# A change to a kernel

A Trainium2 kernel in raw Bass. Each change is traced through the code before it is run; then its result is given, and at the end why.

## The inputs

From the reference program:

~~~python
kernel_name = 'mk_early_fusion_d1_tok_img4096_r4_d1d05e'
~~~

The reference program's inputs, by name, type and shape:

~~~text
x: float32 [16, 128, 64, 2]
txt: float32 [16, 32, 1024]
L0_tok_log_dt: float32 [128]
L0_tok_B: float32 [128, 64, 2]
L0_tok_inv_A_real: float32 [128, 64]
L0_tok_A_imag: float32 [128, 64]
L0_attn_weight: float32 [1024, 1024]
L0_attn_mask: int32 [1024, 1024]
L0_ffn_gate: float32 [8, 16]
L0_ffn_kernel: float32 [1024, 1024]
L0_ffn_bias: float32 [1024]
L0_ffn_lora_A: float32 [16, 32, 1024]
L0_ffn_lora_B: float32 [16, 1024, 32]
L0_ffn_lora_A_shared: float32 [32, 1024]
L0_ffn_lora_B_shared: float32 [1024, 32]
~~~

## The kernel

This version passes the check below. Parts that the changes do not touch are left out, as marked.

~~~python
import math
from contextlib import ExitStack
import concourse.bass as bass
from concourse import mybir
def build_fusion_layer(
    nc: bass.Bass,
    x: bass.AP,
    txt: bass.AP,
    log_dt: bass.AP,
    B: bass.AP,
    inv_A_real: bass.AP,
    A_imag: bass.AP,
    attn_w: bass.AP,
    attn_mask: bass.AP,
    gate: bass.AP,
    ffn_w: bass.AP,
    bias: bass.AP,
    lora_A: bass.AP,
    lora_B: bass.AP,
    lora_A_shared: bass.AP,
    lora_B_shared: bass.AP,
    out: bass.AP,
):
    F32, F32R, I32 = mybir.dt.float32, mybir.dt.float32r, mybir.dt.int32
    ALU, ACT, AX = mybir.AluOpType, mybir.ActivationFunctionType, mybir.AxisListType
    P = 128
    CH, H, N, _ = x.shape
    _, TXT, D = txt.shape
    ROWS = H + TXT
    NB, NLORA = gate.shape
    RANK = lora_A.shape[1]
    KC = D // P
    HALF = D // 2
    GR = 32
    NT = CH * GR // P
    CPT = CH // NT
    HBLK = H // GR
    GROUPS = HBLK + 1
    STEP, NA = P, D // P
    NB0, NB1 = 8, 16
    HS = GR // NT
    NE = NB0 + NB1 + NA
    GP = P // RANK
    NG = NLORA // GP
    LR = 3 * RANK
    LK = LR + 1
    OPB = D // P
    EPS = 1e-5
    MAGIC = 1.5 * 2.0 ** 23
    TWO_PI = 6.283185
    PI_1, PI_2, PI_3 = 6.28125, 1.93500518798828125e-3, 3.0199157663e-7
    LN2_HI, LN2_LO = 0.693359375, -2.12194440e-4
    taps = nc.dram_tensor("taps", [H, CH, D], F32, kind="Internal").ap()
    mid = nc.dram_tensor("mid", [GROUPS, NT, P, D], F32, kind="Internal").ap()
    ctx = ExitStack()
    with ctx:
        def sem(name):
            return ctx.enter_context(nc.semaphore(name))
        KB = 1024
        base = 16512
        at = {"end": base}
        def place(name, shape, dt, offset):
            size = 4
            for n in shape[1:]:
                size *= n
            at["end"] = offset + size
            return nc.alloc_sbuf_tensor_at(name, shape, dt, offset=offset)
        def after(name, shape, dt):
            return place(name, shape, dt, (at["end"] + 31) // 32 * 32)
        W0 = base
        w1_hi = place("w1_hi", [P, KC, D], F32R, W0)
        w1_lo = after("w1_lo", [P, KC, D], F32R)
        b_hi = place("b_hi", [LK, NT, D], F32R, W0)
        b_lo = after("b_lo", [LK, NT, D], F32R)
        S0 = W0 + 64 * KB
        c_re = place("c_re", [P, H, CH], F32, S0)
        c_im = after("c_im", [P, H, CH], F32)
        modes = after("modes", [P, 6, H], F32)
        turn = after("turn", [P, GR, NE], F32)
        mag = after("mag", [P, GR, NE], F32)
        decay = after("decay", [P, GR, NE], F32)
        SN = 2 * NB0 + 2 * NB1 + 3 * NA
        wave = after("wave", [P, GR, SN], F32)
        fdec = after("fdec", [P, 2, GR, NA], F32)
        lead = after("lead", [P, 2, GR, NA], F32)
        lead2 = after("lead2", [P, 2, GR, NA], F32)
        right = [after(f"right{i}", [P, HS, STEP], F32) for i in range(2)]
        left = [after(f"left{i}", [P, HS, CH, NA], F32) for i in range(2)]
        ST = at["end"]
        rtmp = after("rtmp", [P, HS, STEP], F32)
        ltmp = after("ltmp", [P, HS, CH, NA], F32)
        SK = at["end"]
        kst = [after(f"kst{i}", [P, HS, STEP], F32) for i in range(2)]
        assert at["end"] <= S0 + 80 * KB, at["end"] - S0
        x_nat = place("x_nat", [P, CH, N, 2], F32, ST)
        x_dup = place("x_dup", [P, 2, CH, 2, N], F32, S0 + 31 * KB)
        modes_in = place("modes_in", [P, 6, 2, N], F32, S0 + 55 * KB)
        XW = N + 1
        par = place("par", [P, 24, XW], F32, SK)
        pint = after("pint", [P, XW], I32)
        b_nat = after("b_nat", [P, N, 2], F32)
        a_nat = place("a_nat", [P, NG, D], F32, S0)
        bl_by_o = place("bl_by_o", [P, NG, OPB, GP, RANK], F32, S0)
        bl_nat = after("bl_nat", [P, NLORA, OPB, RANK], F32)
        b_tr = after("b_tr", [P, NG, D], F32)
        g_mat = after("g_mat", [P, NG, NB * RANK], F32)
        as_nat = after("as_nat", [RANK, D], F32)
        bs_nat = after("bs_nat", [P, OPB, RANK], F32)
        g_sel = after("g_sel", [NLORA, NG, P], F32)
        g_col = after("g_col", [P, NG, NB], F32)
        gate_t = after("gate_t", [NLORA, NB], F32)
        assert at["end"] <= S0 + 64 * KB
        w2_hi = place("w2_hi", [P, KC, D], F32R, S0)
        w2_lo = after("w2_lo", [P, KC, D], F32R)
        w2_raw = place("w2_raw", [P, KC, D], F32, S0 + 32 * KB)
        b_full = place("b_full", [LK, NT, D], F32, S0 + 64 * KB)
        A0 = S0 + 80 * KB
        w_nat = [place(f"w_nat{i}", [P, D], F32, at_) for i, at_ in
                 enumerate((A0, A0 + 4 * KB, A0 + 8 * KB, S0 + 47 * KB))]
        m_nat = [place(f"m_nat{i}", [P, D], I32, at_) for i, at_ in
                 enumerate((A0 + 12 * KB, A0 + 16 * KB, A0 + 20 * KB, S0 + 51 * KB))]
        a_hi = place("a_hi", [P, KC, NT, LR], F32R, A0)
        a_lo = after("a_lo", [P, KC, NT, LR], F32R)
        h_t = [place("h_t0", [P, D], F32, A0 + 24 * KB)] + [after(f"h_t{i}", [P, D], F32) for i in (1, 2, 3)]
        d_t = after("d_t", [P, D], F32)
        d_hl = [after(f"d_hl{i}", [P, KC, 2, P], F32R) for i in range(2)]
        d_hi, d_lo = ([d[:, :, z, :] for d in d_hl] for z in range(2))
        ident = after("ident", [P, P], F32)
        blocks = after("blocks", [P, P], F32)
        msum = [after(f"msum{i}", [P, D // 32], F32) for i in range(2)]
        etab = after("etab", [P, 2, NE], F32)
        half_pi = after("half_pi", [P, 2], F32)
        stat = after("stat", [P, 2, 6], F32)
        mv = after("mv", [P, 2], F32)
        sc = after("sc", [P, 8], F32)
        assert at["end"] <= 229368, at["end"]
        etab_i = place("etab_i", [P, 2, NE], I32, SK + 7 * KB + 512)
        rank_id = place("rank_id", [P, RANK], F32, S0 + 63 * KB)
        own_rows = place("own_rows", [LR, P], F32, W0 + 32 * KB)
        ax_f = after("ax_f", [LR, P], F32)
        ax_g = after("ax_g", [LR, P], F32)
        ax_hi = [after(f"ax_hi{i}", [LK, P], F32R) for i in range(2)]
        ax_lo = [after(f"ax_lo{i}", [LK, P], F32R) for i in range(2)]
        def banks(name, n):
            return ctx.enter_context(nc.psum_tensor(name, [P, n * HALF], F32))
        acc = [banks(f"acc{i}", 2) for i in range(2)]
        tp = [banks(f"tp{i}", 1) for i in range(2)]
        side = [banks(f"side{i}", 1) for i in range(2)]
        dup_ok = sem("dup_ok")
        bl_ok = sem("bl_ok")
        const_ok = sem("const_ok")
        par_in = sem("par_in")
        x_in = sem("x_in")
        w_in = [sem(f"w_in{i}") for i in range(4)]
        h_in = [sem(f"h_in{i}") for i in range(4)]
        h_out = [sem(f"h_out{i}") for i in range(4)]
        own = sem("own")
# ... lines 158 to 161 left out
        turn1_ok, sin1_ok = sem("turn1_ok"), sem("sin1_ok")
        modes_ok, msum_ok = sem("modes_ok"), sem("msum_ok")
        bs_ok, mask_ok = sem("bs_ok"), sem("mask_ok")
        acc_free = sem("acc_free")
        tp_full = sem("tp_full")
        hi_ok = sem("hi_ok")
        lo_ok = sem("lo_ok")
        var_ok, sd_ok = sem("var_ok"), sem("sd_ok")
        d_ok = sem("d_ok")
        gemm_ok = sem("gemm_ok")
        tab_ok, wave_ok = sem("tab_ok"), sem("wave_ok")
        lead_ok, ltmp_ok = sem("lead_ok"), sem("ltmp_ok")
        rmul_ok, lmul_ok = sem("rmul_ok"), sem("lmul_ok")
        r_ok, l_ok = sem("r_ok"), sem("l_ok")
        k_ok, k_ev = sem("k_ok"), sem("k_ev")
        k_out = [sem(f"k_out{i}") for i in range(4)]
        gate_in = sem("gate_in")
        la_in, lb_in = sem("la_in"), sem("lb_in")
        sel_ok, col_ok, g_ok = sem("sel_ok"), sem("col_ok"), sem("g_ok")
        a_ps, a_hi_ok, a_lo_ok = sem("a_ps"), sem("a_hi_ok"), sem("a_lo_ok")
        bt_ps, bt_ev = sem("bt_ps"), sem("bt_ev")
        bm_ps, bm_ev = sem("bm_ps"), sem("bm_ev")
        w2_in, w2_hi_ok, w2_lo_ok = sem("w2_in"), sem("w2_hi_ok"), sem("w2_lo_ok")
        rows_ok = sem("rows_ok")
        b_hi_ok, b_lo_ok = sem("b_hi_ok"), sem("b_lo_ok")
        ax_ps, ax_f_ok, ax_hi_ok, ax_lo_ok = sem("ax_ps"), sem("ax_f_ok"), sem("ax_hi_ok"), sem("ax_lo_ok")
        WU = KC
        UNITS = ["w0", "w1", "t0", "w2", "w3", "t1", "w4", "w5", "w6", "w7"]
        def tile_unit(t):
            return UNITS.index(f"t{t}") if isinstance(t, int) and t < 2 else WU + t
        def weight_unit(i):
            return UNITS.index(f"w{i}")
        G1 = GROUPS * NT
        KU = 10
        def h_count(phase, m):
            if phase == 1:
                return 64 * m + 16
            return 64 * HBLK + 32 + 16 * m
        block = ctx.enter_context(nc.Block())
        @block.sync
        def _(sp):
            def load_w(i):
                sp.dma_start(m_nat[i % 4][:, :], attn_mask[i * P:(i + 1) * P, :]).then_inc(w_in[i % 4], 16)
                sp.dma_start(w_nat[i % 4][:, :], attn_w[i * P:(i + 1) * P, :]).then_inc(w_in[i % 4], 16)
            def load_text(s):
                sp.dma_start(h_t[s][:, :], txt[CPT * s:CPT * (s + 1), :, :].rearrange("c t d -> (c t) d"))\
                  .then_inc(h_in[s], 16)
            sp.dma_start(par[:, 0, 0:N], A_imag).then_inc(par_in, 16)
            sp.dma_start(par[:, 1, 0:N], inv_A_real).then_inc(par_in, 16)
            sp.dma_start(par[:, 1, N:XW], log_dt.rearrange("(h o) -> h o", o=1)).then_inc(par_in, 16)
            sp.dma_start(b_nat[:, :, :], B).then_inc(par_in, 16)
            load_w(0)
            load_w(1)
            load_text(0)
            load_w(2)
            load_w(3)
            sp.dma_start(x_nat[:, :, :, :], x.rearrange("c h n z -> h c n z")).then_inc(x_in, 16)
            load_text(1)
            for i in range(4, KC):
                sp.wait_ge(msum_ok, i - 3)
                sp.wait_ge(tp_full, 2 * weight_unit(i - 4) + 2)
                load_w(i)
            load_text(2)
            load_text(3)
            def store_taps(m, s):
                sp.wait_ge(k_ev, KU + 2 * (NT * m + s) + 2)
                sp.dma_start(taps[bass.ds(GR * m + HS * s, HS), :, :].rearrange("h c (a b) -> (c a) h b", b=STEP),
                             kst[s % 2][:, :, :]).then_inc(k_out[s], 16)
            def store_mid(m, s):
                sp.wait_ge(acc_free, NT * m + s + 1)
                sp.dma_start(mid[bass.ds(m, 1), s, :, :].rearrange("o p d -> (o p) d"), h_t[s][:, :])\
                  .then_inc(h_out[s], 16)
            def load_block(m, s):
                sp.wait_ge(h_out[s], 16 * (m + 1))
                for c in range(CPT):
                    sp.dma_start(h_t[s][c * GR:(c + 1) * GR, :],
                                 taps[bass.ds(GR * m, GR), CPT * s + c, :]).then_inc(h_in[s], 16)
            def load_mid(g, slot, s):
                sp.dma_start(h_t[s][:, :], mid[bass.ds(slot, 1), s, :, :].rearrange("o p d -> (o p) d"))\
                  .then_inc(h_in[s], 16)
            def block_io(m, lora):
                first = isinstance(m, int) and m == 0
                if first:
                    store_mid(m, 0)
                store_taps(m, 0)
                if first:
                    store_mid(m, 1)
                if not first:
# ... lines 250 to 275 left out
            block_io(HBLK - 1, True)
            last = HBLK
            store_mid(last, 0)
            store_mid(last, 1)
            sp.wait_ge(h_out[0], 16 * GROUPS)
            load_mid(0, 1, 0)
            sp.wait_ge(bm_ev, 4)
            sp.dma_start(w2_raw[:, :, :], ffn_w.rearrange("(k p) n -> p k n", p=P)).then_inc(w2_in, 16)
            for s in range(2, NT):
                store_mid(last, s)
                sp.wait_ge(h_out[s - 1], 16 * GROUPS)
                load_mid(0, 1, s - 1)
            sp.wait_ge(h_out[NT - 1], 16 * GROUPS)
            load_mid(0, 1, NT - 1)
            def store_out(g, s):
                sp.wait_ge(acc_free, G1 + NT * g + s + 1)
                for c in range(CPT):
                    sp.dma_start(out[CPT * s + c, bass.ds(GR * g, GR), :], h_t[s][c * GR:(c + 1) * GR, :])\
                      .then_inc(h_out[s], 16)
            def next_in(g, slot, s):
                sp.wait_ge(h_out[s], 16 * GROUPS + 64 * (g + 1))
                load_mid(g + 1, slot, s)
            def group_io(g, slot):
                for s in range(NT):
                    store_out(g, s)
                    if s:
                        next_in(g, slot, s - 1)
                next_in(g, slot, NT - 1)
            with sp.Fori(0, HBLK - 1) as g:
                group_io(g, g + 2)
# ... lines 306 to 310 left out
        def exp_parts(e, then, fused, src, w, k, r, p, two_k):
            then(e.tensor_scalar(k, src, 1.0 / math.log(2.0), MAGIC, ALU.mult, ALU.add))
            then(e.tensor_scalar(k, k, MAGIC, None, ALU.subtract))
            fused(r, k, -LN2_HI, src, ALU.mult, ALU.add, w)
            fused(r, k, -LN2_LO, r, ALU.mult, ALU.add, w)
            then(e.tensor_scalar(p, r, 1.0 / math.factorial(7), None, ALU.mult))
            for n in range(6, 0, -1):
                fused(p, p, 1.0 / math.factorial(n), r, ALU.add, ALU.mult, w)
            then(e.tensor_scalar(two_k, k, 127.0, 2.0 ** 23, ALU.add, ALU.mult))
        def over_e(ap, n):
            return ap.unsqueeze(2).to_broadcast([P, GR, n])
        def over_h(ap, n):
            return ap.unsqueeze(1).to_broadcast([P, GR, n])
        def raw_turns(e, m):
            for j, e0, n in ((0, 0, NB0), (1, NB0, NB1), (2, NB0 + NB1, NA)):
                ins = e.tensor_tensor(turn[:, :, e0:e0 + n], over_e(modes[:, j, bass.ds(GR * m, GR)], n),
                                      over_h(etab[:, 0, e0:e0 + n], n), ALU.mult)
            return ins
        def exponents(e, m):
            return e.tensor_tensor(decay[:, :, :], over_e(modes[:, 3, bass.ds(GR * m, GR)], NE),
                                   over_h(etab[:, 1, :], NE), ALU.mult)
        @block.gpsimd
        def _(pool):
            n_own = [0]
            def then(ins):
                n_own[0] += 1
                ins.then_inc(own_pool, 1)
                pool.wait_ge(own_pool, n_own[0])
            nc.gpsimd.memset(blocks[:, :], 0.0).then_inc(own_pool, 1)
            nc.gpsimd.memset(half_pi[:, 0:1], math.pi / 2)
# ... lines 341 to 351 left out
            G = nc.gpsimd
            A = lambda j: par[:, j, 0:N]
            def fused(dst, a, scalar, b, op0, op1, w=N):
                then(G.tensor_scalar(par[:, 20, 0:w], a, scalar, None, op0))
                then(G.tensor_tensor(dst, par[:, 20, 0:w], b, op1))
            def wrap(dst, src, tmp):
                then(G.tensor_scalar(tmp, src, MAGIC, MAGIC, ALU.add, ALU.subtract))
                then(G.tensor_tensor(dst, src, tmp, ALU.subtract))
            pool.wait_ge(exp_ok, 1)
            dt = par[:, 8, N:XW]
            then(G.tensor_tensor(A(14), A(8), A(8), ALU.mult))
# ... lines 363 to 371 left out
            wrap(A(4), A(6), A(5))
            G.tensor_copy(modes_in[:, 0, 0, :], A(4)).then_inc(turn1_ok, 1)
            for j, mul in ((1, NB0), (2, STEP)):
                then(G.tensor_scalar(A(6), A(4), float(mul), None, ALU.mult))
                wrap(modes_in[:, j, 0, :], A(6), A(5))
            G.tensor_copy(modes_in[:, 3, 0, :], A(9))
            exp_parts(G, then, fused, A(9), N, A(5), A(6), A(7), pint[:, 0:N])
            tk = pint[:, 0:N].bitcast(F32)
            then(G.tensor_tensor(A(11), A(7), tk, ALU.mult))
            fused(A(11), tk, -1.0, A(11), ALU.add, ALU.add)
            pool.wait_ge(sin1_ok, 1)
            fused(A(12), A(3), -2.0, A(3), ALU.mult, ALU.mult)
            fused(A(12), A(11), 1.0, A(12), ALU.add, ALU.mult)
            then(G.tensor_tensor(A(12), A(12), A(11), ALU.add))
            fused(A(13), A(11), 1.0, A(2), ALU.add, ALU.mult)
            pool.wait_ge(recip_ok, 1)
            then(G.tensor_tensor(A(15), A(13), A(0), ALU.mult))
            then(G.tensor_tensor(A(16), A(12), A(8), ALU.mult))
# ... lines 390 to 397 left out
            then(G.tensor_tensor(A(18), b_im, A(16), ALU.mult))
            then(G.tensor_tensor(modes_in[:, 4, 0, :], A(17), A(18), ALU.subtract))
            then(G.tensor_tensor(A(17), b_re, A(16), ALU.mult))
            then(G.tensor_tensor(A(18), b_im, A(15), ALU.mult))
            then(G.tensor_tensor(modes_in[:, 5, 0, :], A(17), A(18), ALU.add))
            G.tensor_copy(modes_in[:, :, 1, :], modes_in[:, :, 0, :]).then_inc(modes_ok, 1)
            pool.wait_ge(k_ev, 4)
            pool.wait_ge(etab_ok, 1)
            raw_turns(G, 0).then_inc(turn0_ok, 1)
            exponents(G, 0)
            pool.wait_ge(whole0_ok, 1)
            G.tensor_tensor(turn[:, :, :], turn[:, :, :], mag[:, :, :], ALU.subtract).then_inc(turn0_ok, 1)
            def add_factors(m, s):
                q = NT * m + s
                if s == 0:
                    pool.wait_ge(lead_ok, m + 1)
                if not (isinstance(q, int) and q == 0):
                    pool.wait_ge(l_ok, q)
                G.tensor_tensor(ltmp[:, :, :, :],
                                c_im[:, bass.ds(GR * m + HS * s, HS), :].unsqueeze(3).to_broadcast([P, HS, CH, NA]),
                                lead[:, 1, HS * s:HS * (s + 1), :].unsqueeze(2).to_broadcast([P, HS, CH, NA]),
                                ALU.mult).then_inc(ltmp_ok, 1)
                pool.wait_ge(rmul_ok, q + 1)
                G.tensor_tensor(right[s % 2][:, :, :], right[s % 2][:, :, :], rtmp[:, :, :], ALU.add)\
                 .then_inc(r_ok, 1)
                if isinstance(m, int) and m == 0:
                    return
                pool.wait_ge(lmul_ok, q + 1)
                pool.wait_ge(ltmp_ok, q + 1)
                G.tensor_tensor(left[s % 2][:, :, :, :], left[s % 2][:, :, :, :], ltmp[:, :, :, :], ALU.add)\
                 .then_inc(l_ok, 1)
            for s in range(NT):
                add_factors(0, s)
            with pool.Fori(1, HBLK) as m:
                for s in range(NT):
                    add_factors(m, s)
            pool.wait_ge(gate_in, 16)
            then(nc.gpsimd.memset(g_sel[:, :, :], 0.0))
            nc.gpsimd.affine_select(out=g_sel[:, :, :].rearrange("n g (j r) -> n g j r", r=RANK),
                                    in_=g_sel[:, :, :].rearrange("n g (j r) -> n g j r", r=RANK),
                                    compare_op=ALU.not_equal, fill=1.0, base=0,
                                    pattern=[[-GP, NG], [-1, GP], [0, RANK]], channel_multiplier=1)\
              .then_inc(sel_ok, 1)
            pool.wait_ge(lb_in, 48)
            pool.wait_ge(a_ps, KC)
            for g in range(NG):
                nc.gpsimd.tensor_copy(bl_by_o[:, g, :, :, :],
                                      bl_nat[:, GP * g:GP * (g + 1), :, :].rearrange("p n c r -> p c n r"))\
                  .then_inc(bl_ok, 1)
            pool.wait_ge(gemm_ok, G1)
            then(nc.gpsimd.memset(own_rows[2 * RANK:LR, :], 1.0))
            then(nc.gpsimd.memset(own_rows[0:2 * RANK, :], 0.0))
            for i in range(2):
                then(nc.gpsimd.memset(ax_hi[i][LR:LK, :].bitcast(F32), 1.0))
                then(nc.gpsimd.memset(ax_lo[i][LR:LK, :].bitcast(F32), 0.0))
# ... lines 453 to 455 left out
        def _(act):
            def hi_unit(u, dst):
                for b in range(2):
                    act.wait_ge(tp_full, 2 * u + b + 1)
                    nc.scalar.activation(dst[:, 4 * b:4 * b + 4, :],
                                         tp[b][:, :].rearrange("p (k r) -> p k r", k=4), ACT.Copy)\
                      .then_inc(hi_ok, 1)
            def hi_tile(t, s):
                if not (isinstance(t, int) and t < 2):
                    act.wait_ge(gemm_ok, t - 1)
                hi_unit(tile_unit(t), d_hi[s % 2])
            def std(t):
                act.wait_ge(var_ok, t + 1)
                nc.scalar.activation(sc[:, 1:2], sc[:, 0:1], ACT.Sqrt).then_inc(sd_ok, 1)
            def waves(m):
                act.wait_ge(tab_ok, m + 1)
                if not (isinstance(m, int) and m == 0):
                    act.wait_ge(rmul_ok, NT * m)
                nc.scalar.activation(decay[:, :, :], decay[:, :, :], ACT.Exp)
                re, im = slice(0, N), slice(N, P)
                def put(part, w0, n, e0, form):
                    src = mag if form.endswith("cos") else turn
                    scale = {"cos": -TWO_PI, "-cos": TWO_PI, "sin": TWO_PI, "-sin": -TWO_PI}[form]
                    bias_ap = {"cos": half_pi[part, 0:1], "-cos": half_pi[part, 1:2]}.get(form, 0.0)
                    return nc.scalar.activation(wave[part, :, w0:w0 + n], src[part, :, e0:e0 + n], ACT.Sin,
                                                bias=bias_ap, scale=scale)
                put(re, 0, NB0, 0, "cos")
                put(im, 0, NB0, 0, "sin")
                put(re, NB0, NB0, 0, "sin")
                put(im, NB0, NB0, 0, "cos")
                w0, e0 = 2 * NB0, NB0
                put(slice(0, P), w0, NB1, e0, "cos")
                put(re, w0 + NB1, NB1, e0, "-sin")
                put(im, w0 + NB1, NB1, e0, "sin")
                w0, e0 = 2 * NB0 + 2 * NB1, NB0 + NB1
                put(re, w0, NA, e0, "cos")
                put(im, w0, NA, e0, "-sin")
                put(re, w0 + NA, NA, e0, "-sin")
                put(im, w0 + NA, NA, e0, "-cos")
                put(re, w0 + 2 * NA, NA, e0, "-cos")
                put(im, w0 + 2 * NA, NA, e0, "sin").then_inc(wave_ok, 1)
            def taps_out(m, s):
                if s >= 2:
                    act.wait_ge(k_out[s - 2], 16 * (m + 1))
                for b in range(2):
                    act.wait_ge(k_ok, KU + 2 * (NT * m + s) + b + 1)
                    nc.scalar.activation(kst[s % 2][:, 4 * b:4 * b + 4, :],
                                         side[b][:, :].rearrange("p (h b) -> p h b", b=STEP), ACT.Copy)\
                      .then_inc(k_ev, 1)
            def modes_out():
                for g in range(2):
                    act.wait_ge(k_ok, 2 + g + 1)
                    n = (4, 2)[g]
                    nc.scalar.activation(modes[:, 4 * g:4 * g + n, :],
                                         side[g][:, 0:n * P].rearrange("p (j h) -> p j h", j=n), ACT.Copy)\
                      .then_inc(k_ev, 1)
            def double(z, g):
                nc.scalar.copy(x_dup[:, z, 4 * g:4 * g + 4, :, :],
                               x_nat[:, 4 * g:4 * g + 4, :, z].unsqueeze(2).to_broadcast([P, 4, 2, N]))\
                  .then_inc(dup_ok, 1)
            def hi_weight(i):
                hi_unit(weight_unit(i), w1_hi[:, :, i * P:(i + 1) * P])
            def c_out(g):
                act.wait_ge(k_ok, (g if g < 2 else g + 2) + 1)
                dst = (c_re, c_im)[g // 4]
                nc.scalar.activation(dst[:, :, 4 * (g % 4):4 * (g % 4) + 4],
                                     side[g % 2][:, :].rearrange("p (c h) -> p h c", c=4), ACT.Copy)\
                  .then_inc(k_ev, 1)
            hi_weight(0)
            std(0)
            hi_weight(1)
            hi_tile(0, 0)
            hi_weight(2)
            hi_weight(3)
            act.wait_ge(turn1_ok, 1)
            nc.scalar.activation(par[:, 2, 0:N], par[:, 4, 0:N], ACT.Sin, scale=TWO_PI)
            nc.scalar.activation(par[:, 3, 0:N], par[:, 4, 0:N], ACT.Sin, scale=TWO_PI / 2).then_inc(sin1_ok, 1)
            act.wait_ge(x_in, 16)
            for g in range(4):
                double(0, g)
            std(1)
            hi_tile(1, 1)
            for g in range(4):
                double(1, g)
            for i in range(KC // 2, KC):
                if i == KC // 2 + 1:
                    modes_out()
                if i == KC - 1:
                    std(2)
                c_out(2 * i - KC)
                c_out(2 * i - KC + 1)
                hi_weight(i)
            waves(0)
            std(3)
            hi_tile(2, 2)
            taps_out(0, 0)
            hi_tile(3, 3)
            taps_out(0, 1)
            taps_out(0, 2)
            taps_out(0, 3)
            waves(1)
            std(4)
            hi_tile(4, 0)
            def part1(m, s, more):
                t = NT * m + s
                std(t + 1)
                for part in ((0,), (1, 2), (3,), ())[s]:
                    taps_out(m, part)
                hi_tile(t + 1, s + 1)
                if s == 1 and more:
                    waves(m + 1)
            with act.Fori(1, HBLK - 1) as m:
                for s in range(NT):
                    part1(m, s, True)
            for s in range(NT):
                part1(HBLK - 1, s, False)
# ... lines 572 to 616 left out
            def part2(g, s, more):
                t = G1 + NT * g + s
                act.wait_ge(ax_f_ok, t - G1 + 1)
                nc.scalar.activation(ax_hi[s % 2][0:LR, :], ax_f[:, :], ACT.Copy).then_inc(ax_hi_ok, 1)
                if more:
                    std(t + 1)
                    hi_tile(t + 1, s + 1)
# ... lines 624 to 629 left out
        def _(dve):
            V = nc.vector
            count = {"n": 0, "base": 0}
            def then(ins):
                count["n"] += 1
                ins.then_inc(own, 1)
                dve.wait_ge(own, count["base"] + count["n"])
            def repeat(begin, end, per_iteration, body):
                first, start = count["n"], count["base"]
                with dve.Fori(begin, end) as i:
                    count["base"] = i * per_iteration + (start - begin * per_iteration)
                    body(i)
                assert count["n"] - first == per_iteration, count["n"] - first
                count["base"], count["n"] = start, first + (end - begin) * per_iteration
            def fused(dst, a, scalar, b, op0, op1, w):
                then(V.scalar_tensor_tensor(dst, a, scalar, b, op0, op1))
            W = lambda j: par[:, j, :]
            dve.wait_ge(par_in, 64)
            exp_parts(V, then, fused, W(1), XW, W(5), W(6), W(7), pint[:, :])
            V.scalar_tensor_tensor(W(8), W(7), 1.0, pint[:, :].bitcast(F32), ALU.add, ALU.mult).then_inc(exp_ok, 1)
            dve.wait_ge(const_ok, 1)
            V.tensor_copy(etab[:, :, :], etab_i[:, :, :]).then_inc(etab_ok, 1)
            dve.wait_ge(etab_ok, 1)
            def mask_sums(i):
                dve.wait_ge(w_in[i % 4], 32 * (i // 4 + 1))
                V.tensor_reduce(msum[i % 2][:, :], m_nat[i % 4][:, :].rearrange("p (k j) -> p k j", j=32),
                                AX.X, ALU.add).then_inc(msum_ok, 1)
            def mask_weight(i):
                dve.wait_ge(bs_ok, i + 1)
                rows = w_nat[i % 4][:, :].rearrange("p (k j) -> p k j", j=32)
                V.scalar_tensor_tensor(rows, acc[i % 2][:, HALF:HALF + D // 32].unsqueeze(2)
                                       .to_broadcast([P, D // 32, 32]), 0.0, rows,
                                       ALU.is_gt, ALU.mult).then_inc(mask_ok, 1)
            def lo_unit(u, hi, lo):
                for b in range(2):
                    dve.wait_ge(hi_ok, 2 * u + b + 1)
                    V.tensor_tensor(lo[:, 4 * b:4 * b + 4, :], tp[b][:, :].rearrange("p (k r) -> p k r", k=4),
                                    hi[:, 4 * b:4 * b + 4, :].bitcast(F32), ALU.subtract).then_inc(lo_ok, 1)
            def lo_weight(i):
                cols = slice(i * P, (i + 1) * P)
                lo_unit(weight_unit(i), w1_hi[:, :, cols], w1_lo[:, :, cols])
            def lo_tile(t, s):
                lo_unit(tile_unit(t), d_hi[s % 2], d_lo[s % 2])
            def variance(t, slot, in_count):
                dve.wait_ge(h_in[slot], in_count)
                V.bn_stats(stat[:, 0, :], h_t[slot][:, 0:HALF])
                V.bn_stats(stat[:, 1, :], h_t[slot][:, HALF:D])
                dve.drain()
                then(V.bn_aggr(mv[:, :], stat[:, :, :].rearrange("p a b -> p (a b)")))
                V.tensor_scalar(sc[:, 0:1], mv[:, 1:2], EPS, None, ALU.add).then_inc(var_ok, 1)
            def scale(t, slot):
                dve.wait_ge(sd_ok, t + 1)
                then(V.reciprocal(sc[:, 2:3], sc[:, 1:2]))
                then(V.scalar_tensor_tensor(sc[:, 3:4], sc[:, 2:3], sc[:, 2:3], sc[:, 0:1], ALU.mult, ALU.mult))
                then(V.tensor_scalar(sc[:, 3:4], sc[:, 3:4], -0.5, 1.5, ALU.mult, ALU.add))
                then(V.tensor_tensor(sc[:, 4:5], sc[:, 2:3], sc[:, 3:4], ALU.mult))
                if not (isinstance(t, int) and t == 0):
                    dve.wait_ge(tp_full, 2 * tile_unit(t - 1) + 2)
                V.tensor_scalar(d_t[:, :], h_t[slot][:, :], mv[:, 0:1], sc[:, 4:5], ALU.subtract, ALU.mult)\
                 .then_inc(d_ok, 1)
            def normalise(t, slot, in_count):
                variance(t, slot, in_count)
                scale(t, slot)
            def add_rows(t, s):
                dve.wait_ge(gemm_ok, t + 1)
                V.tensor_tensor(h_t[s][:, :], acc[s % 2][:, :], h_t[s][:, :], ALU.add).then_inc(acc_free, 1)
            def nearest():
                return V.tensor_scalar(mag[:, :, :], turn[:, :, :], MAGIC, MAGIC, ALU.add, ALU.subtract)
            def magnitudes():
                V.tensor_scalar(mag[:, :, :].bitcast(I32), turn[:, :, :].bitcast(I32), 0x7FFFFFFF, None,
                                ALU.bitwise_and).then_inc(tab_ok, 1)
            def turns(m):
                then(raw_turns(V, m))
                then(nearest())
                then(V.tensor_tensor(turn[:, :, :], turn[:, :, :], mag[:, :, :], ALU.subtract))
                exponents(V, m)
                magnitudes()
            def tables(m):
                dve.wait_ge(wave_ok, m + 1)
                w0, e0 = 0, 0
                for n in (NB0, NB1):
                    pair = wave[:, :, w0:w0 + 2 * n].rearrange("p h (z n) -> p h z n", z=2)
                    V.tensor_tensor(pair, pair, decay[:, :, e0:e0 + n].unsqueeze(2).to_broadcast([P, GR, 2, n]),
                                    ALU.mult)
                    w0, e0 = w0 + 2 * n, e0 + n
                then(V.tensor_tensor(fdec[:, :, :, :],
                                     modes[:, 4:6, bass.ds(GR * m, GR)].unsqueeze(3).to_broadcast([P, 2, GR, NA]),
                                     decay[:, :, e0:e0 + NA].unsqueeze(1).to_broadcast([P, 2, GR, NA]), ALU.mult))
                if not (isinstance(m, int) and m == 0):
                    dve.wait_ge(l_ok, NT * m)
                for z, dst in ((0, lead), (1, lead2)):
                    ins = V.tensor_tensor(dst[:, :, :, :],
                                          wave[:, :, w0 + z * NA:w0 + (z + 2) * NA]
                                          .rearrange("p h (z n) -> p z h n", z=2),
                                          fdec[:, z, :, :].unsqueeze(1).to_broadcast([P, 2, GR, NA]), ALU.mult)
                then(ins)
                V.tensor_tensor(lead[:, :, :, :], lead[:, :, :, :], lead2[:, :, :, :], ALU.add).then_inc(lead_ok, 1)
                dve.wait_ge(lead_ok, m + 1)
            def factors(m, s):
                q = NT * m + s
                hs = slice(HS * s, HS * (s + 1))
                first = isinstance(m, int) and q == 0
                if not (isinstance(m, int) and q < 2):
                    dve.wait_ge(k_ok, KU + 2 * q - 2)
                w1 = 2 * NB0
                r4 = right[s % 2][:, :, :].rearrange("p h (b a) -> p h b a", a=NB0)
                t4 = rtmp[:, :, :].rearrange("p h (b a) -> p h b a", a=NB0)
                def outer(dst, w, x0):
                    return V.tensor_tensor(dst, wave[:, hs, w:w + NB1].unsqueeze(3).to_broadcast([P, HS, NB1, NB0]),
                                           wave[:, hs, x0:x0 + NB0].unsqueeze(2).to_broadcast([P, HS, NB1, NB0]),
                                           ALU.mult)
                outer(r4, w1, 0)
                if not first:
                    dve.wait_ge(r_ok, q)
                outer(t4, w1 + NB1, NB0).then_inc(rmul_ok, 1)
                V.tensor_tensor(left[s % 2][:, :, :, :],
                                c_re[:, bass.ds(GR * m + HS * s, HS), :].unsqueeze(3).to_broadcast([P, HS, CH, NA]),
                                lead[:, 0, hs, :].unsqueeze(2).to_broadcast([P, HS, CH, NA]), ALU.mult)\
                 .then_inc(lmul_ok, 1)
                if isinstance(m, int) and m == 0:
                    dve.wait_ge(lmul_ok, q + 1)
                    dve.wait_ge(ltmp_ok, q + 1)
                    V.tensor_tensor(left[s % 2][:, :, :, :], left[s % 2][:, :, :, :], ltmp[:, :, :, :], ALU.add)\
                     .then_inc(l_ok, 1)
            def text(t):
                normalise(t, t, h_count(1, 0))
            mask_sums(0)
            mask_weight(0)
            mask_sums(1)
            mask_weight(1)
            lo_weight(0)
            text(0)
            mask_sums(2)
            lo_weight(1)
            mask_sums(3)
            mask_weight(2)
            lo_tile(0, 0)
            mask_weight(3)
            lo_weight(2)
            dve.wait_ge(den_ok, 1)
            V.reciprocal(par[:, 14, 0:N], par[:, 14, 0:N]).then_inc(recip_ok, 1)
            lo_weight(3)
            mask_sums(4)
            mask_sums(5)
            text(1)
            lo_tile(1, 1)
            mask_weight(4)
            mask_sums(6)
            mask_weight(5)
            lo_weight(4)
            mask_sums(7)
            mask_weight(6)
            lo_weight(5)
            mask_weight(7)
            variance(2, 2, h_count(1, 0))
            dve.wait_ge(turn0_ok, 1)
            nearest().then_inc(whole0_ok, 1)
            scale(2, 2)
            lo_weight(6)
            dve.wait_ge(turn0_ok, 2)
            magnitudes()
            lo_weight(7)
            variance(3, 3, h_count(1, 0))
            add_rows(0, 0)
            tables(0)
            lo_tile(2, 2)
            scale(3, 3)
            factors(0, 0)
            factors(0, 1)
            add_rows(1, 1)
            lo_tile(3, 3)
            factors(0, 2)
            factors(0, 3)
            turns(1)
            add_rows(2, 2)
            normalise(4, 0, h_count(1, 1))
            lo_tile(4, 0)
            tables(1)
            factors(1, 0)
            factors(1, 1)
            add_rows(3, 3)
            def part1(m, s, more):
                t = NT * m + s
                normalise(t + 1, (s + 1) % NT, h_count(1, m + (s + 1) // NT))
                if s == 0 and more:
                    turns(m + 1)
                elif s == 1:
                    factors(m, 3)
                elif s == 2 and more:
                    tables(m + 1)
                lo_tile(t + 1, s + 1)
                if s == 0:
# ... lines 822 to 833 left out
            V.tensor_tensor(g_mat[:, :, :].rearrange("p g (b r) -> p (g b) r", r=RANK),
# ... lines 835 to 837 left out
             .then_inc(g_ok, 1)
            normalise(t0 + 1, 1, h_count(1, HBLK))
            lo_tile(t0 + 1, 1)
            add_rows(t0, 0)
            for k in range(KC):
# ... lines 843 to 846 left out
                V.tensor_tensor(a_lo[:, k, :, 2 * RANK:LR],
                                side[k % 2][:, NB * RANK:(NB + 1) * RANK].unsqueeze(1).to_broadcast([P, NT, RANK]),
                                a_hi[:, k, :, 2 * RANK:LR].bitcast(F32), ALU.subtract).then_inc(a_lo_ok, 1)
            normalise(t0 + 2, 2, h_count(1, HBLK))
            lo_tile(t0 + 2, 2)
            add_rows(t0 + 1, 1)
            normalise(t0 + 3, 3, h_count(1, HBLK))
            lo_tile(t0 + 3, 3)
            add_rows(t0 + 2, 2)
            normalise(G1, 0, h_count(2, 0))
            def w2_low(k):
                dve.wait_ge(w2_hi_ok, k + 1)
                V.tensor_tensor(w2_lo[:, k, :], w2_raw[:, k, :], w2_hi[:, k, :].bitcast(F32), ALU.subtract)\
                 .then_inc(w2_lo_ok, 1)
# ... lines 861 to 866 left out
            def split_up():
                for s in range(NT):
                    dve.wait_ge(b_hi_ok, s + 1)
                    V.tensor_tensor(b_lo[:, s, :], b_full[:, s, :], b_hi[:, s, :].bitcast(F32), ALU.subtract)\
                     .then_inc(b_lo_ok, 1)
            dve.wait_ge(rows_ok, 1)
            def part2(g, s, more):
# ... lines 874 to 881 left out
                if more:
                    normalise(t + 1, (s + 1) % NT, h_count(2, g + (s + 1) // NT))
                    lo_tile(t + 1, s + 1)
                if isinstance(t, int) and t == G1:
# ... lines 886 to 894 left out
        def _(pe):
            mm = nc.tensor.matmul
            pe.wait_ge(const_ok, 1)
            def c_transposes(g):
                pe.wait_ge(dup_ok, g + 1)
                fill = g if g < 2 else g + 2
                if fill >= 2:
                    pe.wait_ge(k_ev, fill - 1)
                for j in range(4):
                    c, z = 4 * (g % 4) + j, g // 4
                    ins = nc.tensor.transpose(side[g % 2][:, j * P:(j + 1) * P],
                                              x_dup[:, z, c, :, :].rearrange("h t n -> h (t n)"), ident[:, :])
                ins.then_inc(k_ok, 1)
            def mode_transposes():
                pe.wait_ge(k_ev, 2)
                pe.wait_ge(modes_ok, 1)
                for g, n in ((0, 4), (1, 2)):
                    for j in range(n):
                        ins = nc.tensor.transpose(side[g][:, j * P:(j + 1) * P],
                                                  modes_in[:, 4 * g + j, :, :].rearrange("h z n -> h (z n)"), ident[:, :])
                    ins.then_inc(k_ok, 1)
            def block_sums(i):
                pe.wait_ge(msum_ok, i + 1)
                if i >= 2:
                    pe.wait_ge(mask_ok, i - 1)
                mm(acc[i % 2][:, HALF:HALF + D // 32], blocks[:, :], msum[i % 2][:, :], start=True, stop=True)\
                  .then_inc(bs_ok, 1)
            def transposes(u, src, first=False):
                for b in range(2):
                    if not first:
                        pe.wait_ge(lo_ok, 2 * u - 1 + b)
                    for j in range(4):
                        k = 4 * b + j
                        ins = nc.tensor.transpose(tp[b][:, j * P:(j + 1) * P], src[:, k * P:(k + 1) * P], ident[:, :])
                    ins.then_inc(tp_full, 1)
            def weight_tile(i):
                pe.wait_ge(mask_ok, i + 1)
                transposes(weight_unit(i), w_nat[i % 4], i == 0)
            def split_mm(dst, l_hi, l_lo, r_hi, r_lo, start, stop):
                mm(dst, l_hi, r_hi, start=start, stop=False)
                mm(dst, l_hi, r_lo, start=False, stop=False)
                return mm(dst, l_lo, r_hi, start=False, stop=stop)
            def tile_transposes(t):
                pe.wait_ge(d_ok, t + 1)
                transposes(tile_unit(t), d_t)
            def product(s, chunks, r_hi, r_lo, end, halves=(0, 1)):
                for k in chunks:
                    for half in halves:
                        cols = slice(half * HALF, (half + 1) * HALF)
                        ins = split_mm(acc[s % 2][:, cols], d_hi[s % 2][:, k, :], d_lo[s % 2][:, k, :],
                                       r_hi[:, k, cols], r_lo[:, k, cols], k == 0, end and k == KC - 1)
                return ins
            def begin(t):
                pe.wait_ge(lo_ok, 2 * tile_unit(t) + 2)
                if not (isinstance(t, int) and t < 2):
                    pe.wait_ge(acc_free, t - 1)
            FIRST, SECOND = range(0, KC // 2), range(KC // 2, KC)
            def tile1(t, s, taps=None, early_taps=None, split=KC // 2):
                begin(t)
                if early_taps is not None:
                    tap_products(*early_taps)
                product(s, range(0, split), w1_hi, w1_lo, True)
                if taps is not None:
                    tap_products(*taps)
                tile_transposes(t + 1)
                product(s, range(split, KC), w1_hi, w1_lo, True).then_inc(gemm_ok, 1)
            def tap_products(m, s):
                q = NT * m + s
                pe.wait_ge(r_ok, q + 1)
                pe.wait_ge(l_ok, q + 1)
                pe.wait_ge(k_ev, KU + 2 * q)
                for h in range(HS):
                    ins = mm(side[h // 4][:, (h % 4) * STEP:(h % 4 + 1) * STEP],
                             left[s % 2][:, h, :, :].rearrange("p c a -> p (c a)"), right[s % 2][:, h, :],
                             start=True, stop=True)
                    if h % 4 == 3:
                        ins.then_inc(k_ok, 1)
# ... lines 972 to 979 left out
            weight_tile(3)
            pe.wait_ge(lo_ok, 2 * weight_unit(3) + 2)
            product(0, FIRST, w1_hi, w1_lo, True, (0,))
            block_sums(4)
# ... lines 984 to 1017 left out
            def block1(m):
                for s in range(NT):
                    tile1(NT * m + s, s, {0: (m, 0), 1: (m, 2)}.get(s), {1: (m, 1), 2: (m, 3)}.get(s),
                          KC // 2 + (1 if s == 3 else 0))
# ... lines 1022 to 1024 left out
            pe.wait_ge(sel_ok, 1)
            pe.wait_ge(k_ev, KU + 2 * t0)
            for g in range(NG):
                ins = mm(side[0][:, g * NB:(g + 1) * NB], g_sel[:, g, :], gate_t[:, :], start=True, stop=True)
# ... lines 1029 to 1078 left out
            def down(t, s):
                for k in range(KC):
                    both = d_hl[s % 2][:, k, :, :].rearrange("p z r -> p (z r)")
                    mm(side[s % 2][0:LR, 0:2 * P], a_hi[:, k, s, :], both, start=(k == 0), stop=False)
                    ins = mm(side[s % 2][0:LR, 0:2 * P], a_lo[:, k, s, :], both, start=False, stop=(k == KC - 1))
                ins.then_inc(ax_ps, 1)
            def up(t, s):
                pe.wait_ge(ax_lo_ok, t - G1 + 1)
                for half in range(2):
                    cols = slice(half * HALF, (half + 1) * HALF)
                    ins = split_mm(acc[s % 2][:, cols], ax_hi[s % 2][:, :], ax_lo[s % 2][:, :],
                                   b_hi[:, s, cols], b_lo[:, s, cols], False, True)
                return ins
# ... lines 1092 to 1115 left out
_INS = ['x', 'txt', 'L0_tok_log_dt', 'L0_tok_B', 'L0_tok_inv_A_real', 'L0_tok_A_imag', 'L0_attn_weight',
        'L0_attn_mask', 'L0_ffn_gate', 'L0_ffn_kernel', 'L0_ffn_bias', 'L0_ffn_lora_A', 'L0_ffn_lora_B',
        'L0_ffn_lora_A_shared', 'L0_ffn_lora_B_shared']
_OUTS = [((16, 160, 1024), 'float32')]
def kernel(**inputs):
# ... lines 1121 to 1126 left out
    for name in _INS:
        a = _np.ascontiguousarray(inputs[name])
        arrays[f"in_{name}_dram"] = a
        args.append(nc.dram_tensor(f"in_{name}_dram", a.shape, _mybir.dt.from_np(a.dtype), kind="ExternalInput").ap())
    for i, (shape, dtype) in enumerate(_OUTS):
        dt = _mybir.dt.from_np(_np.dtype(dtype))
        args.append(nc.dram_tensor(f"out_{i}_dram", shape, dt, kind="ExternalOutput").ap())
# ... lines 1134 to 1138 left out
~~~

## The check

Each version is built for the chip and then run in the instruction-level simulator with its race detector on. The run must end, and the outputs must be finite and agree with the reference within bounds. A version can fail by a data race, a semaphore race, a deadlock, NaN or inf, wrong values, a read of memory that it has not written, or a refusal by the build. The simulator fills memory that was never written with NaN and refuses most reads of bytes that still belong to an earlier tile. The race detector takes semaphore waits and drains, with what follows from them, as order. Queue order serves between TensorE's matmuls and transposes, except in the row-tile case below; on another engine it does not order a compute instruction's write after an earlier compute instruction's read, whatever the distance. It also counts as data races, when nothing orders them, two engines on one PSUM bank and 32-partition quadrant, reads included; two matmuls from different row tiles of one tiling mode into one bank and quadrant; and two Pool instructions in which different Q7 cores both read or both write the same 16 partitions, the cores being counted from each operand's start partition. A wait on an engine's compute instruction covers its earlier compute instructions. Most reads of SBUF or PSUM bytes last written under another tensor's name are refused, padding included.

## Change 1, to the kernel above

~~~diff
--- before.py
+++ after.py
@@ -540,12 +540,13 @@
             for i in range(KC // 2, KC):
                 if i == KC // 2 + 1:
                     modes_out()
-                if i == KC - 1:
+                if i == KC - 2:
                     std(2)
                 c_out(2 * i - KC)
                 c_out(2 * i - KC + 1)
                 hi_weight(i)
-            waves(0)
+                if i == KC - 2:
+                    waves(0)
             std(3)
             hi_tile(2, 2)
             taps_out(0, 0)
@@ -779,19 +780,19 @@
             lo_weight(4)
             mask_sums(7)
             mask_weight(6)
-            lo_weight(5)
-            mask_weight(7)
-            variance(2, 2, h_count(1, 0))
             dve.wait_ge(turn0_ok, 1)
             nearest().then_inc(whole0_ok, 1)
-            scale(2, 2)
-            lo_weight(6)
+            lo_weight(5)
+            variance(2, 2, h_count(1, 0))
             dve.wait_ge(turn0_ok, 2)
             magnitudes()
+            scale(2, 2)
+            mask_weight(7)
+            lo_weight(6)
+            tables(0)
             lo_weight(7)
             variance(3, 3, h_count(1, 0))
             add_rows(0, 0)
-            tables(0)
             lo_tile(2, 2)
             scale(3, 3)
             factors(0, 0)
~~~

### Trace

1. The hunks, in diff order.
 - ACT: `std(2)` moves from i = 7 to i = 6. It touches sc, var_ok and sd_ok.
 - ACT: `waves(0)` moves from after the loop to the end of trip i = 6. It touches tab_ok, decay, turn, mag, wave and wave_ok, and now stands before c_out(6), c_out(7) and hi_weight(7).
 - DVE: the turn0_ok ≥ 1 wait and `nearest()` go ahead of lo_weight(5), `magnitudes()` ahead of scale(2), and mask_weight(7) behind scale(2).
 - DVE: `tables(0)` goes from after add_rows(0, 0) to between lo_weight(6) and lo_weight(7). It touches wave, fdec, lead, lead2 and lead_ok.

2. Numbers: D = 1024, KC = 8, H = 128, N = 64, CH = 16, NT = 4, HS = 8, KU = 10. The units are w0=0, w1=1, t0=2, w2=3, w3=4, t1=5, w4..w7=6..9.

3. Does the early turn0_ok wait lock up? Pool reaches `raw_turns(G, 0)` after `pool.wait_ge(k_ev, 4)`, which is c_out(0), c_out(1) and the two modes_out copies. ACT does these before hi_weight(5). lo_weight(5) needs hi_ok = 16 from hi_weight(5), which follows modes_out on ACT, so nothing leading to modes_out could have needed lo_weight(5) or the mask_weight(7) behind it. `nearest()` signals whole0_ok and Pool answers with turn0_ok = 2. No cycle.

4. Does std(2) at i = 6 wait on something behind it? It needs var_ok = 3. variance(2) follows lo_weight(5), fed by hi_weight(5) one trip earlier. h_in[2] comes after load_w(7), whose waits are msum_ok 4 and tp_full 10, both early. sd_ok = 3 then releases scale(2). The mv overwrite after scale(1)'s read is covered by `dve.drain()`.

5. Does waves(0) wait on something behind it? tab_ok = 1 comes from magnitudes(), before scale(2) on DVE. hi_weight(6) needs weight_tile(6): mask_ok 7 and lo_ok through unit 7, both signalled by then. The PE prologue (984-1017) is left out, but the printed helper asks for mask_ok 8 only at weight_tile(7), and DVE reaches mask_weight(7) before tables(0). No hang shows.

6. What do the early wave writes land on? From S0: turn 19-23 KiB, mag 23-27, decay 27-31, wave 31-40, fdec 40-42, lead 42-44, lead2 44-46. x_dup covers 31-47, with 2 KiB per c_transposes group: g = 4 at 39-41, g = 5 at 41-43, g = 6 at 43-45, g = 7 at 45-47. Before waves(0), ACT has run c_out(5), whose wait is k_ok ≥ 8, so PE reads of groups 0 to 5 are over. The wave write at 31-40 is closed by that wait.

7. Are lead and lead2 equally covered? They overlap groups 6 and 7. Formerly wave_ok followed c_out(7), hence k_ok ≥ 10. Now wave_ok follows only k_ok ≥ 8. If PE issues c_transposes(6) and (7) after weight_tile(6), nothing orders those reads before `tables(0)`. Their place is in left-out lines, so this one stays possible, not proved.

8. Who else leaned on waves(0) being last? c_out(g) writes `dst = (c_re, c_im)[g // 4]`, columns 4·(g % 4) onward: g = 6 fills c_im channels 8-11 and g = 7 fills channels 12-15. The readers:
 - DVE factors reads c_re, groups 0-3, all before wave_ok. Closed.
 - Pool `add_factors(0, 0)`: with q = 0 its only wait before the multiply is `pool.wait_ge(lead_ok, m + 1)`, i.e. lead_ok ≥ 1. The multiply reads `c_im[:, bass.ds(GR * m + HS * s, HS), :]`, all 16 channels.

9. Does lead_ok = 1 imply c_out(6) and c_out(7)? It is raised in tables(0) after `dve.wait_ge(wave_ok, m + 1)`. wave_ok is on the last put of waves(0), now ahead of both copies on ACT. The other DVE waits before it reach at most hi_ok = 18 (hi_weight(6)), sd_ok = 3, turn0_ok = 2 and bs_ok = 8; none is signalled after c_out(6). Pool's earlier waits, the last of them k_ev ≥ 4, etab_ok and whole0_ok, cover neither copy, while these copies raise k_ev to 9 and 10. So the ACT writes of c_im[:, :, 8:16] and the Pool read of rows 0-7 have no order, whatever the hidden PE order is.

10. Would it show as something else first? ACT issues c_out(6) straight behind waves(0), while DVE still has the several operations of tables(0) to do, so the values probably land in time. If they did not, Pool would read unwritten c_im, but the missing order exists either way. The remaining moves, lo_weight(7) behind tables(0) and mask_weight(7) in place on w_nat3 at 47-51 KiB, do not touch lead2, which ends at 46 KiB.

11. Weighing: no deadlock was found. The ACT write against the Pool read of c_im is unordered on every schedule; the x_dup overlap with lead/lead2 is a likely second of the same kind. The forecast is a data race, with a small chance of an unwritten read being reported instead.

Verdict before the run: it fails with a data race (chance of passing: 4 in 100).

### Result

The version failed with a data race.

~~~text
RaceCondition: Single-core race (core 0)
WRITE(lead_61) without proper synchronization with prior op READ(x_dup_72) which is PE instruction #159, but this WRITE is only synchronized with PE instructions through #158.
Prior Instruction I-3092 :  PE Matmult wait:S[k_ev]>=7 out=[dt.float32@side0_set:[[512, 128], [1, 128]]] in=[dt.float32@ident_108_set:[[128, 128], [1, 128]], dt.float32@x_dup_72_set+3072:[[4096, 128], [1, 128]]] start_tensor_calc=True stop_tensor_calc=True is_transpose=True tile_size=(128, 128) tile_position=(0, 0) 
Current Instruction I-1659 : DVE TensorTensor wait:S[own]>=28 out=[dt.float32@lead_61_set:[[512, 128], [1, 512]]] in=[dt.float32@wave_59_set+48:[[2304, 128], [8, 2], [72, 32], [1, 8]], dt.float32@fdec_60_set:[[512, 128], [0, 2], [1, 256]]] op=AluOpType.mult 
~~~

## Trying a fix

Step 7 found this. The prior read, `x_dup` offset 3072, is 2048 + 8·128: z = 1, c = 8, the first transpose of `c_transposes(6)`, fill 8, `k_ev` ≥ 7. The `lead` write lacks it. Step 9's `c_im` gap needs the same supply: `c_out(7)` before `lead_ok`, hence `k_ev` ≥ 10 = KU.

~~~diff
--- before.py
+++ after.py
@@ -719,4 +719,6 @@
                 if not (isinstance(m, int) and m == 0):
                     dve.wait_ge(l_ok, NT * m)
+                else:
+                    dve.wait_ge(k_ev, KU)
                 for z, dst in ((0, lead), (1, lead2)):
                     ins = V.tensor_tensor(dst[:, :, :, :],
~~~

The eight c_out calls and two modes_out copies make `k_ev` 10, so both x_dup groups are read and c_im is complete before lead is written; Pool inherits this through `lead_ok`. The risk is a deadlock. ACT puts c_out(7) before hi_weight(7), so PE could never have needed lo_weight(7) or anything behind it for `c_transposes(7)`, and mask_weight(7) and lo_weight(6) are already done. A second race from left-out PE lines remains a modest risk. Chance of passing: 88 in 100.

The patched version passed the check.

The run confirms that `k_ev` ≥ KU before the `lead` products satisfies the detector and ends without deadlock; the patched version was not run on a chip. It cures the fault and keeps `waves(0)` early, but those products no longer overlap `c_out(6)` and `c_out(7)`. Waiting for `k_ok` ≥ 10 on DVE and `k_ev` ≥ 10 before Pool's first multiply should also serve by the printed code; that form was not run. Neither fault was cured alone.

## Why change 1 failed

The check's rule decides: a write needs a wait that covers another engine's earlier read of the same bytes. Before the change, `wave_ok` came after `c_out(7)` and gave that order. For `c_im` the rule is that a read needs a wait covering the write, and the same place on ACT supplied it.

A chip could be harmed: the Trainium skill's architecture page calls engines independent and unsynced access to the same memory a real hazard. An early DVE write would put `lead` values into the transposes that fill `c_im`; how often is not run.

The trace in hindsight. The outcome was right, but step 11 put the `c_im` pair first and the reported one second. Step 7 had the reported pair as possible; its doubt rested on the left-out PE order. The result settles it for group 6. The message does not name group 7, but the `k_ok` counts put its transposes behind group 6 on PE, and DVE takes no wait between the `lead` and `lead2` writes, so `lead2` against group 7 was open too.

In `tables(0)` the `lead` write precedes `lead_ok`, which Pool awaits, so the `x_dup` pair is met first.

Steps 8 and 9 recount correctly. That second fault was never reported by a run; the patched version does not have it, since DVE passes its new wait before it raises `lead_ok`. Step 5 also leaned on the left-out prologue.

To carry over. When a producer is moved ahead of later copies on its engine, list what its semaphore used to imply: recheck both the buffers sharing bytes with its consumers' outputs and the data that those copies supplied.
